# A change to a kernel

A Trainium2 kernel in Tile for eight cores. Each change is traced through the code before it is run; then its result is given, and at the end why.

## The inputs

From the reference program:

~~~python
kernel_name = 'mk_seq_postln_d1_jaxref_r8_abd0ee'
def setup_float32(seed: int=0):
    np.random.seed(seed)
    _w = jnp.asarray
    def _L0_attn_setup():
        import jax, jax.numpy as jnp
        import numpy as np
        MAX_WAVELENGTH = 10000.0
        NEG_INF = -1000000000.0
        def apply_rope(x):
            S, D = (x.shape[1], x.shape[-1])
            inv_freq = 1.0 / MAX_WAVELENGTH ** (jnp.arange(0, D, 2, dtype=jnp.float32) / D)
            t = jnp.arange(S, dtype=jnp.float32)[:, None] * inv_freq[None, :]
            emb = jnp.concatenate([t, t], axis=-1)
            cos = jnp.cos(emb)[None, :, None, :].astype(x.dtype)
            sin = jnp.sin(emb)[None, :, None, :].astype(x.dtype)
            x1, x2 = jnp.split(x, 2, axis=-1)
            rotated = jnp.concatenate([-x2, x1], axis=-1)
            return x * cos + rotated * sin
        key = jax.random.key(0)
        k1, k2, k3 = jax.random.split(key, 3)
        B, S, dim = (2, 256, 128)
        x = jax.random.normal(k1, (B, S, dim), dtype=jnp.float32)
        w_qkv = jax.random.normal(k2, (dim, 3 * dim), dtype=jnp.float32) * dim ** (-0.5)
        w_proj = jax.random.normal(k3, (dim, dim), dtype=jnp.float32) * dim ** (-0.5)
        b_proj = jnp.zeros((dim,), dtype=jnp.float32)
        return {'x': x, 'w_qkv': w_qkv, 'w_proj': w_proj, 'b_proj': b_proj}
    _L0_attn_in = _L0_attn_setup()
    def _L0_ffn_setup():
        import jax, jax.numpy as jnp
        import numpy as np
        N_EMBD = 128
        NUM_EXPERTS = 8
        TOP_K = 2
        D_FF = 4 * N_EMBD
        B, S = (4, 256)
        key = jax.random.key(0)
        ks = jax.random.split(key, 7)
        scale = lambda fan_in: 1.0 / np.sqrt(fan_in)
        x = jax.random.normal(ks[0], (B, S, N_EMBD), dtype=jnp.float32)
        W_router = jax.random.normal(ks[1], (N_EMBD, NUM_EXPERTS), dtype=jnp.float32) * scale(N_EMBD)
        b_router = jnp.zeros((NUM_EXPERTS,), dtype=jnp.float32)
        W1 = jax.random.normal(ks[2], (NUM_EXPERTS, N_EMBD, D_FF), dtype=jnp.float32) * scale(N_EMBD)
        b1 = jnp.zeros((NUM_EXPERTS, D_FF), dtype=jnp.float32)
        W2 = jax.random.normal(ks[3], (NUM_EXPERTS, D_FF, N_EMBD), dtype=jnp.float32) * scale(D_FF)
        b2 = jnpp = jnp.zeros((NUM_EXPERTS, N_EMBD), dtype=jnp.float32)
        return {'x': x, 'W_router': W_router, 'b_router': b_router, 'W1': W1, 'b1': b1, 'W2': W2, 'b2': b2}
    _L0_ffn_in = _L0_ffn_setup()
    _d = {'L0_attn_x': _L0_attn_in['x'], 'L0_attn_w_qkv': _L0_attn_in['w_qkv'], 'L0_attn_w_proj': _L0_attn_in['w_proj'], 'L0_attn_b_proj': _L0_attn_in['b_proj'], 'L0_ffn_W_router': _L0_ffn_in['W_router'], 'L0_ffn_b_router': _L0_ffn_in['b_router'], 'L0_ffn_W1': _L0_ffn_in['W1'], 'L0_ffn_b1': _L0_ffn_in['b1'], 'L0_ffn_W2': _L0_ffn_in['W2'], 'L0_ffn_b2': _L0_ffn_in['b2']}
    _x0 = _d['L0_attn_x']
    _d['L0_attn_x'] = jax.random.normal(jax.random.fold_in(jax.random.key(0), 1), (16, 256, 128), dtype=_x0.dtype)
    del _x0
    return _d
def setup_inputs():
    return {k: jnp.asarray(v).astype(jnp.bfloat16) for k, v in setup_float32(0).items()}
~~~

## The kernel

This version passes the check below.

~~~python
import contextlib
import ml_dtypes
import numpy as np
from concourse import mybir
F32 = mybir.dt.float32
F16 = mybir.dt.float16
BF16 = mybir.dt.bfloat16
ALU = mybir.AluOpType
ACTF = mybir.ActivationFunctionType
P = 128
S = 256
NB = 2
E = 8
FF = 512
SCALE = 8.0 ** -0.5
EPS = 1e-5
BIAS = {}
for _u in range(4):
    BIAS["prep", _u] = -1000 * _u
    BIAS["sc", _u] = -1000 * _u
    BIAS["ch", _u] = 3000 - 1000 * _u
    BIAS["moe", _u] = -8000 - 3000 * _u
BANKS = {"A": [0, 1, 2, 3], "M": [4, 5], "Y": [4, 5], "O": [6], "Z": [7, 6]}
class Buf:
    def __init__(self, cls):
        self.cls, self.bank, self.users, self.left = cls, None, 0, 0
class Op:
    def __init__(self, eng, cost, fn, r, w, bufs, bias):
        self.eng, self.cost, self.fn, self.bufs, self.bias = eng, cost, fn, bufs, bias
        self.r, self.w = r, w
        self.pred, self.succ = [], []
        self.bl = 0.0
class Plan:
    LAT = {("PE", "DVE"): 200, ("PE", "ACT"): 210, ("DVE", "DVE"): 125, ("ACT", "ACT"): 150, ("PE", "PE"): 0, ("POOL", "POOL"): 100}
    def __init__(self, banks, ready):
        self.ops, self.lw, self.lr = [], {}, {}
        self.banks, self.ready = banks, ready
        self.tag, self.bias, self.wait = None, {}, 60.1
        self.extra, self.delta = 256, {}
        self.need, self.phase, self.fill_from = 3300, 8600.0, 600.0
    def op(self, eng, cost, fn, r=(), w=(), bufs=(), bias=0, weight=1.0, lag=0.0):
        if not isinstance(eng, dict):
            eng = {eng: cost}
        if "PE" in eng and isinstance(cost, tuple):
            eng = {"PE": cost[0] * 0.5 + cost[1]}
        tile_cost = cost if isinstance(cost, tuple) else None
        o = Op(eng, min(eng.values()), fn, r, w, bufs, bias)
        o.tag, o.key = self.tag, len(self.ops)
        o.pe, o.weight, o.lag = tile_cost, weight, lag
        pred = {}
        for b in bufs:
            b.users += 1
        o.raw = set()
        for t in r:
            for p in self.lw.get(t, []):
                pred[id(p)] = p
                o.raw.add(id(p))
        for t in w:
            for p in self.lw.get(t, []) + self.lr.get(t, []):
                pred[id(p)] = p
        for t in r:
            self.lr.setdefault(t, []).append(o)
        for t in w:
            self.lw[t], self.lr[t] = [o], []
        pred.pop(id(o), None)
        o.pred = list(pred.values())
        for p in o.pred:
            p.succ.append(o)
        self.ops.append(o)
        return o
    TICK = 3413.3
    def count(self, t, n):
        k = int((t + self.phase) // self.TICK)
        self.cols[k] = self.cols.get(k, 0) + n
    def rate(self, t):
        k = int((t + self.phase) // self.TICK)
        if self.cols.get(k - 1, 0) < self.need:
            return 0.833
        return 0.417 if self.cols.get(k - 2, 0) < self.need else 0.513
    def run(self, t0=0.0):
        self.cols, self.fill_on = {}, True
        for o in reversed(self.ops):
            o.bl = o.cost + max([s.bl + 110 for s in o.succ], default=0.0)
        for o in self.ops:
            o.prio = o.bl + o.bias + self.bias.get(o.tag, 0.0) + self.delta.get(o.key, 0.0)
            for b in o.bufs:
                b.bank, b.left, b.last = None, b.users, None
        eng_t = {}
        bank_t = {b: 0.0 for bs in self.banks.values() for b in bs}
        held = set()
        free = lambda c: [x for x in self.banks[c] if x not in held]
        left = {id(o): len(o.pred) for o in self.ops}
        avail = [o for o in self.ops if not o.pred]
        order = []
        while avail:
            cands = []
            for o in avail:
                need = [b for b in o.bufs if b.bank is None]
                slot, ok = 0.0, True
                per = {}
                for b in need:
                    per[b.cls] = per.get(b.cls, 0) + 1
                for c, n in per.items():
                    fr = free(c)
                    if len(fr) < n:
                        ok = False
                    else:
                        slot = max(slot, sorted(bank_t[x] for x in fr)[n - 1])
                if not ok:
                    continue
                for e, cost in o.eng.items():
                    dep = max([self.ready.get(t, 0.0) for t in o.r] + [slot])
                    for p in o.pred:
                        dep = max(dep, p.end + o.lag + (self.LAT.get((p.on, e), 130) if p.on != e or id(p) in o.raw else 0))
                    for b in o.bufs:
                        if b.last and b.last[0] != e:
                            dep = max(dep, b.last[1] + (200 if b.last[0] == "PE" else 130))
                    st = max(dep, eng_t.get(e, 0.0), t0)
                    if o.pe:
                        cost = (o.pe[0] + (self.extra if self.fill_on and o.weight < 1 else 0)) * self.rate(st) + o.pe[1]
                    cands.append((st, st + cost, e, o))
            if not cands:
                raise RuntimeError("no bank for any ready instruction")
            best = {}
            for c in cands:
                if len(c[3].eng) > 1:
                    alt = min((d for d in cands if d[3] is c[3]), key=lambda d: d[1])
                    if alt[2] != c[2]:
                        continue
                best.setdefault(c[2], []).append(c)
            pick = None
            for e, cs in best.items():
                m = min(c[0] for c in cs)
                prio = lambda c: c[3].prio
                c = max((c for c in cs if c[0] <= m + self.wait), key=prio)
                fill = [d for d in cs if d[1] <= c[0] + 20]
                if fill:
                    c = max(fill, key=prio)
                if pick is None or c[0] < pick[0]:
                    pick = c
            st, en, e, o = pick
            if e == "PE":
                t, o.fill = max(eng_t.get(e, 0.0), self.fill_from), 0
                while self.fill_on and st - t > 70:
                    n = min(256, int((st - t - 40) / self.rate(t)))
                    if n < 32:
                        break
                    self.count(t, n)
                    o.fill += n
                    t += n * self.rate(t)
                if o.pe:
                    self.count(st, o.pe[0] * o.weight)
                o.extra = self.extra if self.fill_on and o.weight < 1 else 0
                self.count(en, o.extra)
            o.on, o.start, o.end = e, st, en
            eng_t[e] = en
            for b in o.bufs:
                b.last = (e, max(en, b.last[1]) if b.last else en)
                if b.bank is None:
                    b.bank = min(free(b.cls), key=lambda x: bank_t[x])
                    held.add(b.bank)
                    if b.bank == 7:
                        self.fill_on = False
                b.left -= 1
                if b.left == 0:
                    held.discard(b.bank)
                    bank_t[b.bank] = en + 130
                else:
                    bank_t[b.bank] = max(bank_t[b.bank], en)
            order.append(o)
            avail.remove(o)
            for sc in o.succ:
                left[id(sc)] -= 1
                if left[id(sc)] == 0:
                    avail.append(sc)
        assert len(order) == len(self.ops)
        return order
    def replay(self, table):
        eng = {"P": "PE", "A": "ACT", "D": "DVE", "G": "POOL"}
        for o in self.ops:
            for b in o.bufs:
                b.bank, b.left = None, b.users
        freed, held, seq = {b: b - 8 for b in range(8)}, set(), 0
        for t in table.split():
            k, *pads = t[1:].split(":")
            o = self.ops[int(k)]
            o.on = eng[t[0]]
            o.fill, o.extra = ([int(p) for p in pads] + [0, 0])[:2]
            for b in o.bufs:
                if b.bank is None:
                    b.bank = min((x for x in self.banks[b.cls] if x not in held), key=freed.get)
                    held.add(b.bank)
                b.left -= 1
                if b.left == 0:
                    held.discard(b.bank)
                    freed[b.bank], seq = seq, seq + 1
            yield o
    def emit(self, dummy, order=None):
        for o in order or self.run():
            if o.on == "PE" and o.fill:
                dummy(o.fill)
            o.fn(o.on)
            if o.on == "PE" and o.extra:
                dummy(o.extra)
ORDER = """
P19:2472 P62 D1 P29 D20 D0 D63 P21 D2 P119 P25 D22 G3 P27 A120 A26 P125 P121 D23 A126 P28 D24 D122 P4 P31 A5 P68 P6:123 A32 D123 P30 D69 P36 D124 A34
P33 P64 D7 D10 D9 A37 P162 D8 P35 D65 P130 A39 P38:214 P129 D11 A163 P136 D13 G12 P40 P127 A137 D14 P128 D41 P131 A139 D66 G222 D42 P168 P164 D67 A134
P43 P140 D169 P138 D44 A132 D165 P135:208 P45 P84 D46 P133 D17 P70 A85 D47 D141 D48 G15 A88 D50 D142 G49 D16 A71 P143:1199 P77 D18 G89 A144 D54 A74
G72 P145:435 D51 P55 D166 G86 P90 A78 P73 D52 D56 P91 D146 G75 A53 D167 P224 G79 P240 A81 D147 P87 D57 P76 D148 D150 P80 A241 G149 D58 P246 D82 D59
A95 P83:131 D247 P243 P242 A92 P232 D244 G96 P249 G93 A233 P235 D154 P245 A250 D236 P226 P229 A227 P251 D151 D230 P248 P60 P94 P97 D252 A61 P184 P225
P155 P177 D98 A185 D152 D156 P237 D99 A153 P228 D186 A178 D157 P100 P234 D101 P231 A181 D158 D179 P102 D159 A188 D238 P304 G182 P191 A305 D103 G189
P183 P239 D104 A195 P253 D105 D107 P190 G106 P170 A192 D254 D196 P306 D255 D108 A171 P197 D256 P180 D111 G193 P187 G257 P315 A174 D109 D172 P112 P194
P301 D113 A110 D258 G175 P173 A316 P160 P264 D114 D161 P267 A302 D115 D265 P261 P259 A268 P176 P275 D116 D198 P270 A262 D276 P117 P281 A118 P303 A271
D199 P260 P284 D219 A282 P200 P269 D220 D285 P272 A201 P266 D221 P202 P263 D203 P278 D273 P318 A279 P321 P298 D204 A319 D205 P274 D207 G206 D322 P283
A299 P277 D211 P280 P286 D208 P212 D209 P300 D287 A213 P312 A210 P296 P297 P307 A223 D214 D313 P288 P320 P323 D215 D289 P317 D216 D290 D308 P314 G291
P341 G292 P344 D324 A342 P309 P338 D293 A345 P335 D310 P355 G294 A339 G295 P217 P346 D218 P352 A336 D356 P311 A353 P325 P349 D326 P340 A350 D327 P358
D328 P337 G329 A359 P343 P357 D347 P354 P360 P351 D370 D330 P371 D361 P333 G331 P334 P348 G332 D372 P362 D363 D364 A365 D366 D367 G368 G369
"""
def input_shard_spec():
    return {"L0_attn_x": (("core_a", "core_b", "hbm"), None, None)}
def _consts():
    inv = 1.0 / 10000.0 ** (np.arange(0, 8, 2, dtype=np.float64) / 8)
    pos = np.arange(S)
    d = np.arange(P) % 8
    ang = pos[None, :] * inv[d % 4][:, None]
    cos = np.cos(ang)
    sin = np.sin(ang) * np.where(d < 4, -1.0, 1.0)[:, None]
    half = np.concatenate([cos, sin], 1).astype(np.float16).view(np.uint16)
    ident = np.zeros((P, 0))
    masks = np.stack([((np.arange(P) % 32) // 8 == i) for i in range(4)], 1).astype(np.float64)
    tie = np.tile(np.arange(E)[None, :] * 2.0 ** -19, (P, 1))
    front = np.concatenate([masks, tie], 1).astype(ml_dtypes.bfloat16).view(np.uint16)
    ident = ident.astype(ml_dtypes.bfloat16).view(np.uint16)
    return np.concatenate([front, half, ident], 1).view(ml_dtypes.bfloat16)
def kernel(tc, ins, outs):
    nc = tc.nc
    x = ins["L0_attn_x"]
    wqkv_d = ins["L0_attn_w_qkv"]
    wproj_d = ins["L0_attn_w_proj"]
    bproj_d = ins["L0_attn_b_proj"]
    wr_d = ins["L0_ffn_W_router"]
    br_d = ins["L0_ffn_b_router"]
    w1_d = ins["L0_ffn_W1"]
    b1_d = ins["L0_ffn_b1"]
    w2_d = ins["L0_ffn_W2"]
    b2_d = ins["L0_ffn_b2"]
    out = outs[0]
    cn = _consts()
    cst_d = nc.inline_tensor(cn, name="cst_tab")
    with tc.sbuf_pool(name="c", bufs=1) as cp, tc.psum_pool(name="ps", bufs=1) as psp:
        warm = cp.tile([P, 256], BF16, name="warm")
        nc.vector.memset(warm[:], 0.0)
        xs = cp.tile([P, 4, P], BF16, name="x_sb")
        xv = x[:, :, :].rearrange("b (q p) d -> b p q d", p=P)
        nc.sync.dma_start(out=xs[:, 0:2], in_=xv[0])
        wqkv = cp.tile([P, 384], BF16, name="wqkv")
        nc.scalar.dma_start(out=wqkv[:], in_=wqkv_d[:, :])
        cw = cn.shape[1]
        cst = cp.tile([P, cw], BF16, name="cst")
        nc.sync.dma_start(out=cst[:], in_=cst_d[:, :])
        masks, tie = cst[:, 0:4], cst[:, 4:12]
        nc.scalar.dma_start(out=xs[:, 2:4], in_=xv[1])
        pwr = cp.tile([P, P + 2 * E], BF16, name="pwr")
        wproj = pwr[:, 0:P]
        nc.sync.dma_start(out=wproj, in_=wproj_d[:, :])
        iwt = cp.tile([P, P + E], BF16, name="iw")
        iw, ident = iwt[:], iwt[:, 0:P]
        nc.scalar.dma_start(out=iwt[:, P:P + E], in_=wr_d[:, :])
        brow = cp.tile([P, P + E], BF16, name="brow")
        nc.vector.memset(iwt[:, 0:P], 1.0)
        nc.gpsimd.affine_select(out=iwt[:, 0:P], in_=iwt[:, 0:P], pattern=[[1, P]], compare_op=ALU.is_equal, fill=0.0, base=0, channel_multiplier=-1)
        res = cp.tile([P, P], BF16, name="res")
        nc.vector.memset(res[:, 0:P - 1], 1.0)
        nc.gpsimd.affine_select(out=res[:, 0:P - 1], in_=res[:, 0:P - 1], pattern=[[1, P - 1]], compare_op=ALU.is_equal, fill=0.0, base=0, channel_multiplier=-1)
        nc.vector.memset(res[:, P - 1:P], -1.0)
        nc.gpsimd.affine_select(out=res[:, P - 1:P], in_=res[:, P - 1:P], pattern=[[0, 1]], compare_op=ALU.is_gt, fill=0.0, base=P - 1, channel_multiplier=-1)
        x1c = cp.tile([P, 4, P], BF16, name="x1c")
        nc.vector.memset(x1c[:, :, P - 1:P], 1.0)
        cmask = cp.tile([P, P], BF16, name="cmask")
        nc.vector.memset(cmask[:], 0.0)
        nc.gpsimd.affine_select(out=cmask[:], in_=cmask[:], pattern=[[1, P]], compare_op=ALU.is_ge, fill=-1e30, base=0, channel_multiplier=-1)
        tri = cp.tile([P, P], BF16, name="tri")
        nc.vector.memset(tri[:], 1.0)
        nc.gpsimd.affine_select(out=tri[:], in_=tri[:], pattern=[[1, P]], compare_op=ALU.is_ge, fill=0.0, base=0, channel_multiplier=-1)
        ones_sq = cp.tile([P, P], BF16, name="ones_sq")
        nc.vector.memset(ones_sq[:], 1.0)
        nc.vector.memset(brow[:], 0.0)
        b2 = cp.tile([P, P], BF16, name="b2")
        nc.vector.memset(b2[:], 0.0)
        wt_all = cp.tile([P, 4, 64, 2], BF16, name="wt_all")
        mhalf = cp.tile([P, 1], F32, name="mhalf")
        nc.gpsimd.memset(mhalf[:], -0.5)
        epst = cp.tile([P, 1], F32, name="epst")
        nc.gpsimd.memset(epst[:], EPS)
        v = [cp.tile([P, 2, 16, 9], BF16, name=f"v_{b}") for b in range(2)]
        for b in range(2):
            nc.vector.memset(v[b][:, :, :, 8:9], 1.0)
        nc.gpsimd.dma_start(out=brow[0:1, 0:P], in_=bproj_d[:].unsqueeze(0))
        bcol = cp.tile([P, 1], BF16, name="bcol")
        nc.gpsimd.dma_start(out=bcol[:], in_=bproj_d[:].unsqueeze(1))
        brb = cp.tile([P, E], BF16, name="brb")
        nc.gpsimd.dma_start(out=brb[:], in_=br_d[:].partition_broadcast(P))
        nc.gpsimd.dma_start(out=b2[0:2 * E:2, :], in_=b2_d[:, :])
        nc.vector.memset(wt_all[:], 0.0)
        w1 = cp.tile([P, E, FF], BF16, name="w1")
        w1r = cp.tile([P, E, FF], BF16, name="w1r")
        w1p = cp.tile([P, E, FF], BF16, name="w1p")
        w2 = cp.tile([P, E, 4, P], BF16, name="w2")
        for h in range(2):
            es = slice(4 * h, 4 * h + 4)
            nc.sync.dma_start(out=w1[:, es], in_=w1_d[es, :, :].rearrange("e d f -> d e f"))
            nc.sync.dma_start(out=w1r[:, es], in_=w1_d[es, P - 1, :].partition_broadcast(P))
        nc.sync.dma_start(out=w1p[P - 1:P, :, :], in_=b1_d[:, :].unsqueeze(0))
        for h in range(2):
            es = slice(4 * h, 4 * h + 4)
            nc.sync.dma_start(out=w2[:, es], in_=w2_d[es, :, :].rearrange("e (f c) d -> f e c d", f=P))
        banks = [psp.tile([P, 512], F32, name=f"bank{i}") for i in range(8)]
        ready = {"cmask": 2900, "tri": 3150, "x0": 2700, "x1": 3800, "wqkv": 2900, "cst": 3500, "wproj": 4200, "wr": 4200, "bcol": 3200, "brow": 9200, "brb": 4000,
                 "b2": 10800, "w1_0": 7600, "w1_1": 10700, "b1r": 10800, "w2_0": 12400, "w2_1": 14000}
        for q in range(4):
            ready[f"ident{q}"] = 2300
        pl = Plan(BANKS, ready)
        cur = [pl]
        def op(*a, **k):
            return cur[0].op(*a, **k)
        V, G, T, S_ = nc.vector, nc.gpsimd, nc.tensor, nc.scalar
        PEMASK = (0, 2)
        SGRP = ((0, 1), (2, 3))
        def f32(buf, shape):
            n = int(np.prod(shape))
            ap = banks[buf.bank][:, 0:n]
            if len(shape) == 1:
                return ap
            if len(shape) == 2:
                return ap.rearrange("p (a b) -> p a b", b=shape[1])
            return ap.rearrange("p (a b c) -> p a b c", b=shape[1], c=shape[2])
        def b16(buf, shape):
            n = int(np.prod(shape))
            ap = banks[buf.bank][:].bitcast(BF16)[:, 0:n]
            if len(shape) == 1:
                return ap
            return ap.rearrange("p (a b) -> p a b", b=shape[1])
        def copy(e, out, in_):
            if e == "ACT":
                S_.copy(out=out, in_=in_)
            else:
                (V if e == "DVE" else G).tensor_copy(out=out, in_=in_)
        tiles = {}
        def st_(n, shape, dt=F32):
            if n not in tiles:
                tiles[n] = cp.tile([P] + shape, dt, name=n)
            return tiles[n]
        wrot = cp.tile([P, 32, 2, 4], BF16, name="wrot")
        wq4 = wqkv[:, 0:256].rearrange("p (h t f) -> p h t f", t=2, f=4)
        wrotf = wrot[:].rearrange("p h t f -> p (h t f)")
        mask2 = cp.tile([P, 4, 2], F16, name="mask2")
        for t in range(2):
            op("DVE", 102, lambda e, t=t: V.tensor_copy(out=wrot[:, :, t, :], in_=wq4[:, :, 1 - t, :]), r=["wqkv"], w=[f"wrot{t}"])
        op("DVE", 73, lambda e: V.tensor_copy(out=mask2[:], in_=masks.unsqueeze(2).to_broadcast([P, 4, 2])), r=["cst"], w=["mask2"])
        bB = st_("bB", [E])
        csum = st_("csum", [E])
        wpT = cp.tile([P, P], BF16, name="wpT")
        op({"POOL": 150, "DVE": 75}, 0, lambda e: (V if e == "DVE" else G).tensor_tensor(out=bB[:], in0=brb[:], in1=tie, op=ALU.subtract), r=["brb", "cst"], w=["bB"])
        tb, sb = Buf("M"), Buf("M")
        op("PE", (P, 0), lambda e: T.transpose(b16(tb, [P]), wproj, ident), r=["wproj"], w=["tpw"], bufs=[tb])
        op("ACT", 158, lambda e: S_.copy(out=wpT[:], in_=b16(tb, [P])), r=["tpw"], w=["wpT"], bufs=[tb])
        def router_mm(e):
            ps = f32(sb, [4, E])
            T.matmul(ps[:, 0], lhsT=wpT[:], rhs=iwt[:, P:P + E], start=True, stop=True)
            T.matmul(ps[:, 1], lhsT=ones_sq[:], rhs=iwt[:, P:P + E], start=True, stop=True)
            T.matmul(ps[0:1, 2], lhsT=bcol[:], rhs=iwt[:, P:P + E], start=True, stop=True)
        op("PE", 170, router_mm, r=["wpT", "wr", "bcol"], w=["psw"], bufs=[sb])
        op("DVE", 73, lambda e: V.tensor_copy(out=pwr[:, P:P + E], in_=f32(sb, [4, E])[:, 0]), r=["psw"], w=["whi"], bufs=[sb])
        op("DVE", 77, lambda e: V.tensor_tensor(out=pwr[:, P + E:P + 2 * E], in0=f32(sb, [4, E])[:, 0], in1=pwr[:, P:P + E], op=ALU.subtract), r=["psw", "whi"], w=["wlo"], bufs=[sb])
        op("DVE", 73, lambda e: V.tensor_copy(out=csum[:], in_=f32(sb, [4, E])[:, 1]), r=["psw"], w=["csum"], bufs=[sb])
        op("DVE", 73, lambda e: V.tensor_copy(out=brow[0:1, P:P + E], in_=f32(sb, [4, E])[0:1, 2]), r=["psw"], w=["brow2"], bufs=[sb])
        for ex in range(E):
            def f(e, ex=ex):
                (V if e == "DVE" else G).tensor_tensor(out=w1p[0:P - 1, ex], in0=w1[0:P - 1, ex], in1=w1r[0:P - 1, ex], op=ALU.subtract)
            op({"DVE": 335, "POOL": 1105}, 0, f, r=[f"w1_{ex // 4}"], w=[f"w1p{ex}"])
        xT = cp.tile([P, 512], BF16, name="xT")
        qk = [st_(f"qk_{b}", [2, S], F16) for b in range(2)]
        qm = [st_(f"qm_{u}", [4, P], F16) for u in range(4)]
        cs4 = cst[:, 12:524].bitcast(F16).rearrange("p (c s) -> p c s", c=2)
        def prep(u):
            b, q = u // 2, u % 2
            us, qs = slice(u * P, (u + 1) * P), slice(q * P, (q + 1) * P)
            U = f"{u}"
            tp, ps, vp = Buf("M"), Buf("A"), Buf("M")
            t12 = st_(f"t12_{u}", [2, 2, P], F16)
            op("PE", (P, 0), lambda e: T.transpose(b16(tp, [P]), xs[:, u], ident), r=[f"x{b}", "ident0"], w=["tp" + U], bufs=[tp])
            op({"DVE": 131, "ACT": 224}, 0, lambda e: copy(e, xT[:, us], b16(tp, [P])), r=["tp" + U], w=["xT" + U], bufs=[tp])
            def f_qk(e):
                for c, wsrc in enumerate((wqkv, wrotf)):
                    for g in range(2):
                        T.matmul(f32(ps, [2, 2, P])[:, c, g], lhsT=wsrc[:, g * P:(g + 1) * P], rhs=xT[:, us], start=True, stop=True)
            op("PE", (4 * P, 0), f_qk, r=["xT" + U, "wqkv", "wrot0", "wrot1"], w=["ps" + U], bufs=[ps])
            op("DVE", 602, lambda e: V.tensor_tensor(out=t12[:], in0=f32(ps, [2, 2, P]), in1=cs4[:, :, qs].unsqueeze(2).to_broadcast([P, 2, 2, P]), op=ALU.mult), r=["ps" + U, "cst"], w=["t" + U], bufs=[ps])
            op("DVE", 200, lambda e: V.tensor_tensor(out=qk[b][:, :, qs], in0=t12[:, 0], in1=t12[:, 1], op=ALU.add), r=["t" + U], w=["qk" + U])
            def f_qm(e):
                qp = qk[b][:, 0, qs].rearrange("p (s t) -> p s t", t=2).unsqueeze(1).to_broadcast([P, 4, P // 2, 2])
                mk = mask2[:].unsqueeze(2).to_broadcast([P, 4, P // 2, 2])
                V.tensor_tensor(out=qm[u][:].rearrange("p i (s t) -> p i s t", t=2), in0=qp, in1=mk, op=ALU.mult)
            op("DVE", 335, f_qm, r=["qk" + U, "mask2"], w=["qm" + U])
            op("PE", (P, 0), lambda e: T.matmul(f32(vp, [P]), lhsT=xT[:, us], rhs=wqkv[:, 256:384], start=True, stop=True), r=["xT" + U, "wqkv"], w=["vp" + U], bufs=[vp])
            op({"ACT": 224, "DVE": 200}, 0, lambda e: copy(e, v[b][:, q, :, 0:8], f32(vp, [16, 8])), r=["vp" + U], w=["v" + U], bufs=[vp])
        obuf = [Buf("O") for _ in range(4)]
        def scores(u):
            b, q = u // 2, u % 2
            nk = q + 1
            ks = [f"{u - q + k}" for k in range(nk)]
            def group(g, ig):
                ni = len(ig)
                sp = [Buf("A") for _ in range(4)]
                for j in range(4 if u in PEMASK else 0):
                    op("PE", (ni * P, 0), lambda e, j=j: T.matmul(f32(sp[j], [ni, nk, P])[:, :, nk - 1], lhsT=ident, rhs=cmask[:].unsqueeze(1).to_broadcast([P, ni, P]), start=True, stop=False), r=["cmask"], w=[f"s{u}{g}{j}"], bufs=[sp[j]])
                for jj in SGRP:
                    def f_s(e, jj=jj):
                        for k in reversed(range(nk)):
                            for j in jj:
                                r = slice(32 * j, 32 * j + 32)
                                T.matmul(f32(sp[j], [ni, nk, P])[:, :, k], lhsT=qk[b][r, 1, k * P:(k + 1) * P], rhs=qm[u][r, ig[0]:ig[0] + ni], start=(u not in PEMASK or k < nk - 1), stop=True, tile_position=(32 * j, 0))
                    op("PE", (512, 110), f_s, weight=0.25 * len(jj), r=["qk" + k for k in ks] + [f"qm{u}"] + ([f"s{u}{g}{j}" for j in jj] if u in PEMASK else []), w=[f"s{u}{g}{j}" for j in jj], bufs=[sp[j] for j in jj])
                    for j in jj:
                        pt = st_(f"pt_{u}{g}{j}", [ni, nk, P], BF16)
                        nm = f"p{u}{g}{j}"
                        op("ACT", 478, lambda e, pt=pt, j=j: S_.activation(pt[:], f32(sp[j], [ni, nk, P]), ACTF.Exp, scale=SCALE), r=[f"s{u}{g}{j}"], w=[nm], bufs=[sp[j]])
                        def f_sel(e, pt=pt):
                            dg = pt[:, :, nk - 1]
                            if e == "DVE":
                                V.tensor_tensor(out=dg, in0=dg, in1=tri[:].unsqueeze(1).to_broadcast([P, ni, P]), op=ALU.mult)
                            else:
                                G.affine_select(out=dg, in_=dg, pattern=[[0, ni], [1, P]], compare_op=ALU.is_ge, fill=0.0, base=0, channel_multiplier=-1)
                        if u not in PEMASK:
                            op({"POOL": 579, "DVE": 335} if ni == 4 else {"POOL": 351, "DVE": 200}, 0, f_sel, r=[nm, "tri"], w=[nm])
                        def f_av(e, pt=pt, j=j):
                            o = f32(obuf[u], [16, 9])
                            for ii, i in enumerate(ig):
                                for k in range(nk):
                                    T.matmul(o[:, 4 * j + i], lhsT=pt[:, ii, k], rhs=v[b][:, k, 4 * j + i], start=(k == 0), stop=(k == nk - 1))
                        op("PE", (9 * ni * nk, 120 if nk == 1 else 100), f_av, r=[nm] + ["v" + k for k in ks], w=[f"o{u}{g}{j}"], bufs=[obuf[u]])
            for g, ig in enumerate([(0, 1, 2, 3)] if q == 0 else [(0, 1), (2, 3)]):
                group(g, ig)
        x1T = [st_(f"x1T_{u}", [P], BF16) for u in range(4)]
        wT = [st_(f"wT_{u}", [P], BF16) for u in range(4)]
        rec_all, rec_cl = st_("rec_all", [4, 16, 1]), st_("rec_cl", [64])
        def rstd(mv, rs, ve, tm, ts, tn):
            def f_ve(e):
                if e == "DVE":
                    V.tensor_scalar(out=ve[:], in0=mv[:, 1:2], scalar1=EPS, scalar2=None, op0=ALU.add)
                else:
                    G.tensor_tensor(out=ve[:], in0=mv[:, 1:2], in1=epst[:], op=ALU.add)
            op({"DVE": 69, "POOL": 150}, 0, f_ve, r=[tm], w=[tn])
            op("POOL", 505, lambda e: G.tensor_tensor(out=rs[:], in0=ve[:], in1=mhalf[:], op=ALU.pow), r=[tn], w=[ts])
        def normalize(out, in_, mv, rs):
            V.tensor_scalar(out=out, in0=in_, scalar1=mv[:, 0:1], scalar2=rs[:], op0=ALU.subtract, op1=ALU.mult)
        def chain(u, ob, check=True):
            b, q = u // 2, u % 2
            U = f"{u}"
            xTu = xT[:, u * P:(u + 1) * P]
            rec, at = rec_all[:, u], st_("at" + U, [16, 8], BF16)
            aT = st_("aT" + U, [P], BF16)
            o = lambda: f32(ob, [16, 9])
            on = [f"o{u}{g}{j}" for g in range(1 + q if check else 2) for j in range(4)]
            op("DVE", 165, lambda e: V.reciprocal(rec, o()[:, :, 8:9]), r=on, w=["rec" + U], bufs=[ob])
            op("DVE", 202, lambda e: V.tensor_tensor(out=at[:], in0=o()[:, :, 0:8], in1=rec.to_broadcast([P, 16, 8]), op=ALU.mult), r=["rec" + U] + on, w=["at" + U], bufs=[ob])
            tb, rb = Buf("M"), Buf("M")
            op("PE", (P, 0), lambda e: T.transpose(b16(tb, [P]), at[:].rearrange("p h d -> p (h d)"), ident), r=["at" + U], w=["atp" + U], bufs=[tb])
            op({"DVE": 131, "ACT": 158}, 0, lambda e: copy(e, aT[:], b16(tb, [P])), r=["atp" + U], w=["aT" + U], bufs=[tb])
            rp = lambda: f32(rb, [P + E])
            def f_rp(e):
                T.matmul(rp(), lhsT=xTu, rhs=iw, start=True, stop=False)
                T.matmul(rp(), lhsT=ones_sq[:], rhs=brow[:], start=False, stop=False)
                T.matmul(rp(), lhsT=aT[:], rhs=pwr[:, 0:P + E], start=False, stop=False)
                T.matmul(rp()[:, P:P + E], lhsT=aT[:], rhs=pwr[:, P + E:P + 2 * E], start=False, stop=True)
            op("PE", (3 * 136, 20), f_rp, r=["aT" + U, "xT" + U, "wr", "brow", "brow2", "wproj", "whi", "wlo"], w=["rp" + U], bufs=[rb])
            st, mv, rs = st_("st" + U, [6]), st_("mv" + U, [2]), st_("rs" + U, [1])
            nm = st_("nm" + U, [1])
            op("DVE", 198, lambda e: V.bn_stats(out=st[:], in_=rp()[:, 0:P]), r=["rp" + U], w=["st" + U], bufs=[rb])
            op("DVE", 75, lambda e: V.bn_aggr(out=mv[:], in_=st[:]), r=["st" + U], w=["mv" + U])
            rstd(mv, rs, nm, "mv" + U, "rs" + U, "nm" + U)
            lc, lg, m8, pe, wu, sw = [st_(n + U, [k]) for n, k in (("lc", E), ("lg", E), ("m8", 8), ("pe", E), ("wu", E), ("sw", 1))]
            wt = wt_all[:, u, 0:E]
            op("DVE", 138, lambda e: V.scalar_tensor_tensor(out=lc[:], in0=csum[:], scalar=mv[:, 0:1], in1=rp()[:, P:P + E], op0=ALU.mult, op1=ALU.subtract), r=["mv" + U, "csum", "rp" + U], w=["lc" + U], bufs=[rb])
            op("DVE", 138, lambda e: V.scalar_tensor_tensor(out=lg[:], in0=lc[:], scalar=rs[:], in1=bB[:], op0=ALU.mult, op1=ALU.subtract), r=["lc" + U, "rs" + U, "bB"], w=["lg" + U])
            op("DVE", 77, lambda e: V.max(out=m8[:], in_=lg[:]), r=["lg" + U], w=["m8" + U])
            op("ACT", 193, lambda e: S_.activation(pe[:], lg[:], ACTF.Exp, scale=-1.0, bias=m8[:, 7:8]), r=["lg" + U, "m8" + U], w=["pe" + U])
            op("DVE", 319, lambda e: normalize(x1c[:, u, 0:P - 1], rp()[:, 0:P - 1], mv, rs), r=["rp" + U, "mv" + U, "rs" + U], w=["x1c" + U], bufs=[rb])
            xb_ = Buf("M")
            op("PE", (P, 0), lambda e: T.transpose(b16(xb_, [P]), x1c[:, u], ident), r=["x1c" + U], w=["x1p" + U], bufs=[xb_])
            op({"DVE": 131, "ACT": 158}, 0, lambda e: copy(e, x1T[u][:], b16(xb_, [P])), r=["x1p" + U], w=["x1T" + U], bufs=[xb_])
            op("DVE", 138, lambda e: V.scalar_tensor_tensor(out=wu[:], in0=lg[:], scalar=m8[:, 6:7], in1=pe[:], op0=ALU.is_le, op1=ALU.mult, accum_out=sw[:]), r=["lg" + U, "m8" + U, "pe" + U], w=["wu" + U])
            op("DVE", 75, lambda e: V.reciprocal(sw[:], sw[:]), r=["wu" + U], w=["sw" + U])
            op("DVE", 138, lambda e: V.tensor_scalar(out=wt, in0=wu[:].unsqueeze(2).to_broadcast([P, E, 2]), scalar1=sw[:], scalar2=None, op0=ALU.mult), r=["wu" + U, "sw" + U], w=["wt" + U])
            wb_ = Buf("M")
            op("PE", (P, 0), lambda e: T.transpose(b16(wb_, [P]), wt_all[:, u].rearrange("p e t -> p (e t)"), ident), r=["wt" + U], w=["wtp" + U], bufs=[wb_])
            op({"ACT": 158, "DVE": 131}, 0, lambda e: copy(e, wT[u][:], b16(wb_, [P])), r=["wtp" + U], w=["wT" + U], bufs=[wb_])
        groups = [(0, 1), (2,), (3,)]
        ZS = [[[range(4 * k, 4 * k + 4)] for k in range(2)] for u in range(4)]
        FL = {g: 2 if g == groups[0] else 0 for g in groups}
        mine = {g: cp.tile([P, len(g) * P + FL[g]], BF16, name=f"mine_{g[0]}") for g in groups}
        every = {g: cp.tile([P, 8, len(g) * P + FL[g]] if len(g) > 1 else [P // 2, 8, 2 * P], BF16, name=f"every_{g[0]}") for g in groups}
        okn = st_("okn", [1])
        def flag_out():
            g = groups[0]
            rc = rec_all[:].rearrange("p u h o -> p (u h o)")
            op("DVE", 130, lambda e: V.tensor_scalar(out=rec_cl[:], in0=rc, scalar1=1e-20, scalar2=1e20, op0=ALU.max, op1=ALU.min), r=[f"rec{u}" for u in range(4)], w=["rcl"])
            op("DVE", 130, lambda e: V.scalar_tensor_tensor(out=rec_cl[:], in0=rec_cl[:], scalar=1.0, in1=rc, op0=ALU.mult, op1=ALU.is_equal, accum_out=okn[:]), r=["rcl"], w=["okn"])
            op("DVE", 75, lambda e: V.tensor_copy(out=mine[g][:, 2 * P:2 * P + 2], in_=okn[:].to_broadcast([P, 2])), r=["okn"], w=["okf"])
        def moe(u):
            U = f"{u}"
            yb = Buf("Y")
            y = lambda: f32(yb, [P])
            op("PE", (P, 0), lambda e: T.matmul(y(), lhsT=x1T[u][:], rhs=res[:], start=True, stop=False), r=["x1T" + U], w=["y" + U], bufs=[yb])
            op("PE", (P, 0), lambda e: T.matmul(y(), lhsT=wT[u][:], rhs=b2[:], start=False, stop=False), r=["wT" + U, "b2"], w=["y" + U], bufs=[yb])
            z = st_(f"z_{u}", [E, P], BF16)
            def quad(k):
                zb = Buf("Z")
                for ex in range(4 * k, 4 * k + 4):
                    expert(ex, zb)
                for es in ZS[u][k]:
                    n = len(es)
                    e0, e1 = es[0], es[-1] + 1
                    def f_z(e, e0=e0, e1=e1):
                        src = f32(zb, [4, P])
                        if e == "DVE":
                            V.tensor_tensor(out=z[:, e0:e1], in0=src[:, e0 - 4 * k:e1 - 4 * k], in1=wt_all[:, u, e0:e1, 0:1].to_broadcast([P, e1 - e0, P]), op=ALU.mult)
                        else:
                            S_.activation(z[:, e0], src[:, e0 - 4 * k], ACTF.Copy, scale=wt_all[:, u, e0, 0:1])
                    eng = {"DVE": 66 + 134 * n}
                    op(eng, 0, f_z, r=[f"Y{u}{ex}" for ex in es] + ["wt" + U], w=[f"z{u}{ex}" for ex in es], bufs=[zb])
                    def f_acc(e, es=es):
                        for ex in es:
                            T.matmul(y(), lhsT=ident, rhs=z[:, ex], start=False, stop=ex == E - 1)
                    op("PE", (n * P, 0), f_acc, r=[f"z{u}{ex}" for ex in es] + ["y" + U], w=["y" + U], bufs=[yb])
            def expert(ex, zb):
                hb = Buf("A")
                h = st_(f"h_{u}{ex}", [4, P], BF16)
                nm = f"h{u}{ex}"
                def f_g1(e):
                    for c in range(4):
                        T.matmul(f32(hb, [4, P])[:, c], lhsT=w1p[:, ex].rearrange("p (f c) -> p c f", c=4)[:, c], rhs=x1T[u][:], start=True, stop=True)
                op("PE", (512, 0), f_g1, r=[f"w1p{ex}", "x1T" + U, "b1r"], w=["g" + nm], bufs=[hb])
                def f_relu(e):
                    if e == "ACT":
                        S_.activation(h[:], f32(hb, [4, P]), ACTF.Relu)
                    else:
                        V.tensor_scalar(out=h[:], in0=f32(hb, [4, P]), scalar1=0.0, scalar2=None, op0=ALU.max)
                op({"ACT": 478, "DVE": 598}, 0, f_relu, r=["g" + nm], w=[nm], bufs=[hb])
                def f_g2(e):
                    for c in range(4):
                        T.matmul(f32(zb, [4, P])[:, ex % 4], lhsT=h[:, c], rhs=w2[:, ex, c], start=(c == 0), stop=(c == 3))
                op("PE", (512, 0), f_g2, r=[nm, f"w2_{ex // 4}"], w=[f"Y{u}{ex}"], bufs=[zb])
            for k in range(2):
                quad(k)
            st, mv, rs, nm = st_("yst" + U, [6]), st_("ymv" + U, [2]), st_("yrs" + U, [1]), st_("ynm" + U, [1])
            g = next(g for g in groups if u in g)
            op("DVE", 198, lambda e: V.bn_stats(out=st[:], in_=y()), r=["y" + U], w=["yst" + U], bufs=[yb])
            op("DVE", 75, lambda e: V.bn_aggr(out=mv[:], in_=st[:]), r=["yst" + U], w=["ymv" + U])
            if u == 3:
                op("ACT", 200, lambda e: S_.activation(nm[:], mv[:, 1:2], ACTF.Sqrt, bias=epst[:]), r=["ymv" + U, "sqtab"], w=["ynm" + U])
                op("DVE", 75, lambda e: V.reciprocal(rs[:], nm[:]), r=["ynm" + U], w=["yrs" + U])
            else:
                rstd(mv, rs, nm, "ymv" + U, "yrs" + U, "ynm" + U)
            op("DVE", 319, lambda e: normalize(mine[g][:, (u - g[0]) * P:(u - g[0] + 1) * P], y(), mv, rs), r=["y" + U, "ymv" + U, "yrs" + U], w=[f"mine{g[0]}"], bufs=[yb])
            if u == g[-1]:
                if cur[0] is pl:
                    op("POOL", 60, lambda e: send(cc_[0], g), r=[f"mine{g[0]}", "okf", "entry"], w=[f"sent{g[0]}"])
                    op("POOL", 0, lambda e: receive(cc_[0], g), r=[f"sent{g[0]}"], w=[f"got{g[0]}"])
                else:
                    op("POOL", 150, lambda e: gather(g), r=[f"mine{g[0]}", "okf"], w=["sent"])
        cc_ = []
        def send(cc, g, sem=None):
            cc.remote_dma_broadcast_einops(every[g][:], mine[g][:], remote_sem=sem or cc.sems[groups.index(g)], repeat="R p f -> S p R f" if len(g) > 1 else "R (p t) f -> S p R (t f)", sizes=None if len(g) > 1 else {"t": 2})
        def receive(cc, g, sem=None):
            ev = every[g]
            cc.wait_inc(sem or cc.sems[groups.index(g)], 16, acquire=[ev[:]])
            if len(g) > 1:
                ov = out[:, :, :].rearrange("(r b) (q p) d -> (b q) p r d", b=2, p=P)
                for k, u in enumerate(g):
                    nc.sync.dma_start(out=ov[u], in_=ev[:, :, k * P:(k + 1) * P])
            else:
                o2 = out[:, :, :].rearrange("(r b) (q p t) d -> (b q) p r (t d)", b=2, q=2, t=2)
                nc.sync.dma_start(out=o2[g[0]], in_=ev[:])
        def gather(g):
            with tc.collective(replica_groups=[list(range(8))], shared_outs=[every[g][:]], sems=1) as cc:
                send(cc, g, cc.sems[0])
                receive(cc, g, cc.sems[0])
        def prep_slow(u):
            b, q = u // 2, u % 2
            us, qs = slice(u * P, (u + 1) * P), slice(q * P, (q + 1) * P)
            ps = Buf("A")
            t, q32 = st_("t32", [2, 2, P]), st_(f"qm32_{q}", [4, P])
            kq = st_("qk32", [2, S])
            def f_qk(e):
                for c, wsrc in enumerate((wqkv, wrotf)):
                    for g in range(2):
                        T.matmul(f32(ps, [2, 2, P])[:, c, g], lhsT=wsrc[:, g * P:(g + 1) * P], rhs=xT[:, us], start=True, stop=True)
            op("PE", (4 * P, 0), f_qk, w=["ps"], bufs=[ps])
            op("DVE", 602, lambda e: V.tensor_tensor(out=t[:], in0=f32(ps, [2, 2, P]), in1=cs4[:, :, qs].unsqueeze(2).to_broadcast([P, 2, 2, P]), op=ALU.mult), r=["ps"], w=["t"], bufs=[ps])
            op("DVE", 350, lambda e: V.tensor_tensor(out=kq[:, :, qs], in0=t[:, 0], in1=t[:, 1], op=ALU.add), r=["t"], w=[f"kq{q}"])
            op("DVE", 602, lambda e: V.tensor_tensor(out=q32[:], in0=kq[:, 0, qs].unsqueeze(1).to_broadcast([P, 4, P]), in1=masks.unsqueeze(2).to_broadcast([P, 4, P]), op=ALU.mult), r=[f"kq{q}"], w=[f"q32{q}"])
        def scores_slow(u, ob):
            b, q = u // 2, u % 2
            n = (q + 1) * P
            kq, q32 = st_("qk32", [2, S]), st_(f"qm32_{q}", [4, P])
            def head(h):
                j, i, z = h // 4, h % 4, h % 4
                r = slice(32 * j, 32 * j + 32)
                sb_, tb_ = Buf("A"), Buf("M")
                sc, p, pT, mx = st_(f"sc{z}", [S]), st_(f"px{z}", [S], BF16), st_(f"pT{z}", [2, P], BF16), st_(f"mx{z}", [1])
                op("PE", (4 * n, 110), lambda e: T.matmul(f32(sb_, [n]), lhsT=q32[r, i], rhs=kq[r, 1, 0:n], start=True, stop=True, tile_position=(32 * j, 0)), r=[f"q32{q}", "kq0", "kq1"], w=[f"S{u}{h}"], bufs=[sb_])
                op("ACT", 400, lambda e: S_.copy(out=sc[:, 0:n], in_=f32(sb_, [n])), r=[f"S{u}{h}"], w=[f"sc{z}"], bufs=[sb_])
                op("POOL", 300, lambda e: G.affine_select(out=sc[:, n - P:n], in_=sc[:, n - P:n], pattern=[[-1, P]], compare_op=ALU.is_ge, fill=-1e30, base=0, channel_multiplier=1), r=[f"sc{z}"], w=[f"sc{z}"])
                op("DVE", 350, lambda e: V.tensor_reduce(out=mx[:], in_=sc[:, 0:n], axis=mybir.AxisListType.X, op=ALU.max), r=[f"sc{z}"], w=[f"mx{z}"])
                op("DVE", 75, lambda e: V.tensor_scalar(out=mx[:], in0=mx[:], scalar1=-SCALE, scalar2=None, op0=ALU.mult), r=[f"mx{z}"], w=[f"mx{z}"])
                op("ACT", 400, lambda e: S_.activation(p[:, 0:n], sc[:, 0:n], ACTF.Exp, scale=SCALE, bias=mx[:]), r=[f"sc{z}", f"mx{z}"], w=[f"p{z}"])
                def f_t(e):
                    for k in range(q + 1):
                        T.transpose(b16(tb_, [2, P])[:, k], p[:, k * P:(k + 1) * P], ident)
                op("PE", (n, 110), f_t, r=[f"p{z}"], w=[f"ptp{u}{h}"], bufs=[tb_])
                op("DVE", 200, lambda e: V.tensor_copy(out=pT[:, 0:q + 1], in_=b16(tb_, [2, P])[:, 0:q + 1]), r=[f"ptp{u}{h}"], w=[f"pT{z}"], bufs=[tb_])
                def f_av(e):
                    for k in range(q + 1):
                        T.matmul(f32(ob, [16, 9])[:, h], lhsT=pT[:, k], rhs=v[b][:, k, h], start=(k == 0), stop=(k == q))
                op("PE", (18, 40), f_av, r=[f"pT{z}"], w=[f"o{u}{h // 8}{h % 4}"], bufs=[ob])
            for h in range(16):
                head(h)
        for u in range(4):
            for nm, f in (("prep", prep), ("sc", scores), ("ch", lambda u: chain(u, obuf[u]))):
                pl.tag = (nm, u)
                f(u)
        pl.tag = ("moe", 0)
        flag_out()
        op("POOL", 150, lambda e: cc_.append(stack.enter_context(tc.collective(replica_groups=[list(range(8))], shared_outs=[every[g][:] for g in groups], sems=3))), r=["rec0"], w=["entry"])
        sqd = st_("sqd", [1])
        op("ACT", 1483, lambda e: S_.activation(sqd[:], epst[:], ACTF.Sqrt), r=[f"pe{u}" for u in range(4)] + [f"p{u}{g}{j}" for u in range(4) for g in range(1 + u % 2) for j in range(4)], w=["sqtab"])
        for u in range(4):
            pl.tag = ("moe", u)
            moe(u)
        ev0 = every[groups[0]]
        bad, bad8, onef, flag_i = st_("bad", [1]), st_("bad8", [8]), st_("onef", [1]), cp.tile([1, 1], mybir.dt.int32, name="flag")
        nc.gpsimd.memset(onef[:], 1.0)
        fb = Buf("M")
        pl.tag = ("moe", 1)
        op("DVE", 77, lambda e: V.tensor_scalar(out=bad8[:], in0=ev0[:, :, 2 * P], scalar1=64.0, scalar2=0.0, op0=ALU.not_equal, op1=ALU.add, accum_out=bad[:]), r=["got0"], w=["bad"], lag=2600)
        op("PE", (1, 60), lambda e: T.matmul(f32(fb, [P])[0:1, 0:1], lhsT=bad[:], rhs=onef[:], start=True, stop=True), r=["bad"], w=["badp"], bufs=[fb])
        op("DVE", 65, lambda e: V.tensor_copy(out=flag_i[:], in_=f32(fb, [P])[0:1, 0:1]), r=["badp"], w=["flag"], bufs=[fb])
        pl.bias = BIAS
        def dummy(cols):
            while cols >= 32:
                n = int(min(cols, 256))
                T.matmul(banks[7][:, 0:n], lhsT=warm[:, 0:P], rhs=warm[:, 0:n], start=True, stop=True)
                cols -= n
        ET = mybir.EngineType
        order = tc.manual_schedule(engines={ET.PE, ET.Activation, ET.DVE, ET.Pool})
        with order:
            with contextlib.ExitStack() as stack:
                pl.emit(dummy, pl.replay(ORDER))
        flag = nc.values_load(flag_i[0:1, 0:1], min_val=0, max_val=1024, skip_runtime_bounds_check_because="a count of at most 128 * 8")
        with tc.If(flag > 0):
            slow = cur[0] = Plan(BANKS, {})
            slow.fill_from = 1e12
            for b in range(2):
                for q in range(2):
                    prep_slow(2 * b + q)
                for q in range(2):
                    ob = Buf("O")
                    scores_slow(2 * b + q, ob)
                    chain(2 * b + q, ob, check=False)
            for u in range(4):
                moe(u)
            slow.emit(lambda n: None)
~~~

## The check

Each version is built for the chip and then run in the instruction-level simulator with its race detector on. The run must end, and the outputs must be finite and agree with the reference within bounds. A version can fail by a data race, a semaphore race, a deadlock, NaN or inf, wrong values, a read of memory that it has not written, or a refusal by the build. The simulator fills memory that was never written with NaN and refuses most reads of bytes that still belong to an earlier tile. Tile gives a tile its slot at its first write; tiles of one tag take their slots in the order in which the code first writes them, while other ready work may be reordered; a deadlock over slots is found when the kernel is built.

## Change 1, to the kernel above

~~~diff
--- before.py
+++ after.py
@@ -499,7 +499,7 @@
         ZS = [[[range(4 * k, 4 * k + 4)] for k in range(2)] for u in range(4)]
         FL = {g: 2 if g == groups[0] else 0 for g in groups}
         mine = {g: cp.tile([P, len(g) * P + FL[g]], BF16, name=f"mine_{g[0]}") for g in groups}
-        every = {g: cp.tile([P, 8, len(g) * P + FL[g]] if len(g) > 1 else [P // 2, 8, 2 * P], BF16, name=f"every_{g[0]}") for g in groups}
+        every = {g: cp.tile([P, 8, len(g) * P + FL[g]] if len(g) > 1 else [P, 8 * P], BF16, name=f"every_{g[0]}") for g in groups}
         okn = st_("okn", [1])
         def flag_out():
             g = groups[0]
@@ -571,7 +571,7 @@
                     op("POOL", 150, lambda e: gather(g), r=[f"mine{g[0]}", "okf"], w=["sent"])
         cc_ = []
         def send(cc, g, sem=None):
-            cc.remote_dma_broadcast_einops(every[g][:], mine[g][:], remote_sem=sem or cc.sems[groups.index(g)], repeat="R p f -> S p R f" if len(g) > 1 else "R (p t) f -> S p R (t f)", sizes=None if len(g) > 1 else {"t": 2})
+            cc.remote_dma_broadcast_einops(every[g][:], mine[g][:], remote_sem=sem or cc.sems[groups.index(g)], repeat="R p f -> S p R f" if len(g) > 1 else "R (p t) f -> S (R p) (t f)", sizes=None if len(g) > 1 else {"t": 8})
         def receive(cc, g, sem=None):
             ev = every[g]
             cc.wait_inc(sem or cc.sems[groups.index(g)], 16, acquire=[ev[:]])
@@ -580,8 +580,8 @@
                 for k, u in enumerate(g):
                     nc.sync.dma_start(out=ov[u], in_=ev[:, :, k * P:(k + 1) * P])
             else:
-                o2 = out[:, :, :].rearrange("(r b) (q p t) d -> (b q) p r (t d)", b=2, q=2, t=2)
-                nc.sync.dma_start(out=o2[g[0]], in_=ev[:])
+                o2 = out[:, :, :].rearrange("(r b) (q p t) d -> (b q) r p (t d)", b=2, q=2, t=8)
+                nc.sync.dma_start(out=o2[g[0]], in_=ev[:].rearrange("(r p) f -> r p f", r=8))
         def gather(g):
             with tc.collective(replica_groups=[list(range(8))], shared_outs=[every[g][:]], sems=1) as cc:
                 send(cc, g, cc.sems[0])
~~~

### Trace

1. Hunks. Hunk 1: `every[(2,)]` and `every[(3,)]` go from `[P // 2, 8, 2 * P]` to `[P, 8 * P]`; `every[(0, 1)]` keeps `[128, 8, 258]`. Hunk 2: `send` for single-chunk groups goes from `S p R (t f)`, t=2, to `S (R p) (t f)`, t=8. Hunk 3: `receive` views `out` as `(b q) r p (t d)` with t=8, and reads `ev[:].rearrange("(r p) f -> r p f", r=8)`. No semaphore, PSUM bank, pool tag or ORDER entry changes.

2. Space. Old row: 8 * 256 * 2 = 4096 bytes per partition. New row: 1024 * 2 = 2048 bytes. The two tiles shrink by 4 KiB together per partition, since the Bass allocator reserves a tile's bytes on all 128 partitions. No growth to add up.

3. Element count of the send. `mine[(2,)]` is `[128, 128]`, FL being 0. With t=8, p = 16. One sender supplies 16 * 8 * 128 = 16384 elements. Its destination is 16 partitions of 1024 elements, also 16384. Eight senders cover partitions 0-15, 16-31, ..., 112-127, all of the 128 x 1024 tile.

4. Do two senders overlap, or does any byte stay unwritten? Rank 0 writes partitions 0..15, rank 3 writes 48..63, rank 7 writes 112..127; each fills columns 0..1023. The sets are disjoint and complete, so neither NaN bytes nor a write race arises.

5. Index mapping. Source partition s = 8p + t, column f, goes to partition 16R + p, column 128t + f. Rank 0, s=0: partition 0, column 0. Rank 3, s=77: p=9, t=5, so partition 57, columns 640..767. Rank 7, s=127: p=15, t=7, so partition 127, columns 896..1023.

6. Output mapping. `out` is (16, 256, 128); r=8, b=2, q=2, p=16, t=8. For u=2, `o2[2]` is b=1, q=0. Entry (r=3, p=9, t=5) is batch 7, row 9*8 + 5 = 77, which is s=77 of rank 3. For u=3, q=1 the row is 128 + 77 = 205. `u = 2 * b + q` in `prep` agrees, and x is sharded two batches per core. Values land correctly if both patterns are walked in logical order.

7. Is the SBUF read legal? Its pattern is r: step 16 rows, count 8; p: step 1 row, count 16; f: 1024. The second dim steps whole partitions. The Trainium skill's DMA page warns that a non-leading SBUF dim stepping partitions builds and runs but is mis-addressed on the chip, because only dim 0 gives the partition. This is the serious suspicion.

8. Testing it. Here r and p nest: 16 rows * 8 around 1 row * 16 is precisely 128 partitions at step 1, unlike the page's `(k p) f -> p k f`. If the pattern is folded before lowering, it becomes `[[row,128],[1,1024]]`, with the partition in dim 0 only. The DRAM side is r step 65536, then 16 * 1024 contiguous, in the same element order. The printed lines do not show the fold in `dma_start`, so this stays a risk, not a finding. A flat walk would also give the right bytes.

9. Source of `send`: `(p t)` splits the partitions as 16 x 8 with steps 8 and 1, which likewise nests to 128. The old split 64 x 2 needed the same treatment and moved correct data, so the remote helper handles nested partition dims. That is evidence about the helper, not proof for `dma_start`.

10. R inside the partition group: the destination start becomes 16 * R rows instead of R * 256 columns. The starts 0, 16, ..., 112 are inside the tile. The helper's body is not printed, so whether it accepts R there is open.

11. Semaphore: `wait_inc(..., 16, acquire=[ev[:]])` is unchanged, one send per core per group, and the sems come from `cc.sems[groups.index(g)]`. The acquire covers the entire new tile, so the output DMA follows arrival of all eight parts.

12. Other users. `ev0 = every[groups[0]]` keeps its 3-D form for `ev0[:, :, 2 * P]`. `gather` in the slow branch passes `every[g][:]` as `shared_outs` and calls `send` and `receive` with `g`, so it sees the new shape consistently. Apart from the fast path's `tc.collective`, which names them in `shared_outs`, no other line uses the single-chunk `every` tiles.

13. Weighing. Coverage, ordering, indices and space close. The riskiest new access is `ev[:].rearrange("(r p) f -> r p f", r=8)`; what favours it is that its two partition dims nest to 128 consecutive partitions. Failure would most likely be a build refusal there or at `(R p)`. The forecast is a pass, with marked uncertainty.

Verdict before the run: it passes the check (chance of passing: 57 in 100).

### Result

The version read memory that it had not written, or went out of bounds.

~~~text
concourse.bass_interp.WorkerFailure: Worker process crashed during simulation: 4 (exit code 1), 7 (exit code 1), 8 (exit code 1)
Worker 4 raised ValueError: every_2_197: access pattern [[16384, 8], [1, 16384]] at element offset 0, with 2-byte elements, spans bytes [0, 32768) of each partition, counted from the tensor's first byte there, but the tensor's bytes there are [0, 2048). On trn2 a run past the end does not wrap into the next partition: it lands on whatever is allocated after the tensor in the same one. Keep the access inside the tensor, or allocate one tensor that covers the whole range
(The other workers' errors are in this exception's `raised`, and on stderr.)
~~~

## Trying a fix

Step 7 names the fault: in `receive`, `(r p) f -> r p f` leaves r in dim 0, 16 * 1024 = 16384, count 8; p and f become one 16384-element run, 32768 bytes against 2048. One copy per r puts p in dim 0 and keeps the layout.

~~~diff
--- before.py
+++ after.py
@@ -582,5 +582,6 @@
             else:
                 o2 = out[:, :, :].rearrange("(r b) (q p t) d -> (b q) r p (t d)", b=2, q=2, t=8)
-                nc.sync.dma_start(out=o2[g[0]], in_=ev[:].rearrange("(r p) f -> r p f", r=8))
+                for r in range(8):
+                    nc.sync.dma_start(out=o2[g[0], r], in_=ev[16 * r:16 * r + 16, :])
         def gather(g):
             with tc.collective(replica_groups=[list(range(8))], shared_outs=[every[g][:]], sems=1) as cc:
~~~

Each copy reads 16 partitions of 1024 elements, 2048 bytes apiece, so nothing passes the tile's end. The eight slices cover 128 partitions, and `o2[g[0], r]` has the same 16 by 1024 shape. Space is unchanged; each single-chunk group issues eight copies instead of one, all behind the same acquire. What remains is the send: `(R p)` on the destination and t=8 on the source may hide a second fault. A pass is likelier than not. Chance of passing: 77 in 100.

The patched version passed the check.

The run confirms the split read in `receive` as the only fault in the check's way; the patched version was not run on a chip. The patch cures it: each copy takes its partitions from dim 0, and `send` and the `[P, 8 * P]` layout stay. It adds no order, since all copies follow the same acquire. It gives up the single output copy of each single-chunk group for eight.

## Why change 1 failed

The deciding rule comes from the Trainium skill's SBUF and DMA pages: in an SBUF operand only dim 0 gives the partition, and later dims run along that partition's row. The kernel before the change was protected because it passed `ev[:]` unsplit, with p leading its output view as well.

A chip would be harmed: by the DMA page, such a source, issued from SP among others, builds, runs and reads what is allocated after the tensor in the same partition. Wrong output rows would follow (not run).

The trace in hindsight. Step 7 found the place and the rule; step 8 talked it away. It supposed that r and p might fold "before lowering" into `[[row,128],[1,1024]]`, and left that open as a risk. It never weighed that p and f are the other contiguous pair. Its remark that "A flat walk would also give the right bytes" supposes a walk that the rule cited in step 7 rules out. Its contrast with the page's `(k p) f -> p k f` gave no shelter, since here too a non-leading dim, p, steps partitions.

Step 9's analogy with `send` proved nothing for `dma_start`, as the step itself said. Step 13 expected a build refusal if anything failed; the error came during simulation. The question that step 10 left open about `(R p)` is settled for this check: the patched version keeps it and passes. Steps 3 to 6 hold.

To carry over. When a change splits the partition axis of an SBUF tile with `rearrange` for a DMA, write out dim 0's step and count and compare the bytes that the remaining dims span, first to last, with one partition's row; nesting evenly in flat numbering does not make the split legal.
